# A change to a kernel

A Trainium2 kernel in raw Bass. Each change is traced through the code before it is run; then its result is given, and at the end why.

## The inputs

From the reference program:

~~~python
kernel_name = 'mk_xattn_ffn_d1_seqx_r4_51f25f'
~~~

The reference program's inputs, by name, type and shape:

~~~text
x: float32 [4, 512, 512]
itok_BxS_13_99985: int32 [4, 512]
ctx_2048: float32 [4, 512, 512]
L0_ffn_router_w: float32 [8, 512]
L0_ffn_wg: float32 [8, 512, 512]
L0_ffn_wu: float32 [8, 512, 512]
L0_ffn_wd: float32 [8, 512, 512]
~~~

## The kernel

This version passes the check below. Parts that the changes do not touch are left out, as marked.

~~~python
from contextlib import ExitStack
import concourse.bass as bass
from concourse import mybir
ALU = mybir.AluOpType
ACT = mybir.ActivationFunctionType
X = mybir.AxisListType.X
F32 = mybir.dt.float32
F32R = mybir.dt.float32r
BF16 = mybir.dt.bfloat16
F16 = mybir.dt.float16
I16 = mybir.dt.int16
I32 = mybir.dt.int32
# ... lines 13 to 19 left out
B1 = TILES + E1 - 1
B2 = TILES + E2 - 1
MATS = 3 * E2
# ... lines 23 to 28 left out
ROW = D + 8
RSTD, INV, SCALE, NEG, TOKEN, CUBE = range(D, D + 6)
BEYOND = 1.0e9
EARLY, EARLY_AFTER = 5, 14
# ... lines 33 to 35 left out
RING, ROWS = 5, 3
# ... lines 37 to 40 left out
EXTRA = (21, 22)
ORDER = [m for m in range(MATS) if m not in EXTRA]
ABOVE = 2
assert len(ORDER) == TICKS + ABOVE
X_MATRIX = 19
X_USERS = range(RING - 1, B1, RING)
SUM_PIECES = 4
EXTRA_CUTS = (0, 704, 1376, 2048)
SCALE_PIECES = len(EXTRA_CUTS) - 1
FIRST_PIECE = (3, 11)
EXTRA_SUMS = {FIRST_PIECE[i] + j: (i, j) for i in range(2) for j in range(SUM_PIECES)}
EXTRA_TOTAL = {FIRST_PIECE[i] + SUM_PIECES: i for i in range(2)}
EXTRA_MEAN = {FIRST_PIECE[i] + SUM_PIECES + 1: i for i in range(2)}
EXTRA_SCALES = {FIRST_PIECE[i] + SUM_PIECES + 1 + j: (i, j) for i in range(2) for j in range(SCALE_PIECES)}
EXTRA_CUT = {FIRST_PIECE[i] + SUM_PIECES + 1 + SCALE_PIECES: i for i in range(2)}
def moe_program(nc, x_in, tokens_in, ctx_in, router_in, weights_in, out):
    with ExitStack() as whole:
# ... lines 58 to 64 left out
        ternary = sb("ternary", [P, MATS * K * D], BF16)
# ... lines 66 to 71 left out
        row = [sb(f"row{i}", [P, ROW], F32) for i in range(ROWS)]
# ... lines 73 to 77 left out
        before = sb("before", [P, P], F32)
# ... lines 79 to 108 left out
        abs_sum = sb("abs_sum", [P, 2 * len(ORDER)], F32)
# ... lines 110 to 112 left out
        w_mean = sb("w_mean", [P, MATS], F32)
        w_scale = sb("w_scale", [P, MATS], F32)
# ... lines 115 to 118 left out
        ln2 = [sb(f"ln2_{i}", [P, 5], F32) for i in range(2)]
# ... lines 120 to 124 left out
        store_at = [sb(f"store_at{i}", [P, 1], I32) for i in range(ROWS)]
# ... lines 126 to 133 left out
        early_reached, late_reached = sb("early_reached", [P, E2 + 2], F32), sb("late_reached", [P, RUNS + 2], F32)
        early_delta, late_delta = sb("early_delta", [P, E2 + 2], F32), sb("late_delta", [P, RUNS + 2], F32)
        expert_step = sb("expert_step", [P, RUNS], F32)
        in_run = [sb(f"in_run{i}", [P, RUNS], F32) for i in range(2)]
        picked = [sb(f"picked{i}", [P, RUNS + 2], F32) for i in range(2)]
        slot_block = [sb(f"slot_block{i}", [P, 2], F32) for i in range(2)]
        base = [sb(f"base{i}", [P, 1], I32) for i in range(2)]
        expert2 = [sb(f"expert2_{i}", [P, 1], I32) for i in range(2)]
        bound = sb("bound", [P, E2], I32)
        gu_mean, gud_mean = sb("gu_mean", [P, RUNS], F32), sb("gud_mean", [P, RUNS], F32)
        slot_means = [sb(f"slot_means{i}", [P, 2], F32) for i in range(2)]
        spread = sb("spread", [P, 2 * B2], F32)
        by_slot = [sb("by_slot0", [P, 2 * EARLY], F32), sb("by_slot1", [P, 2 * (B2 - EARLY)], F32)]
        cap_scale, down_size = sb("cap_scale", [P, B2], F32), sb("down_size", [P, B2], F32)
        least_max = sb("least_max", [P, B2], F32)
        out_scale = sb("out_scale", [P, B2], F32)
        fac = [sb(f"fac{i}", [P, 3], F32) for i in range(2)]
        with ExitStack() as inner:
            stack.append(inner)
            h = sb("h", [P, D], F32)
            hT_lo = sb("hT_lo", [P, D], F32R)
            ctx_hi = sb("ctx_hi", [P, E1 * K * D], F32R)
            ctx_lo = sb("ctx_lo", [P, E1 * K * D], F32R)
            stack.pop()
        t8 = [sb(f"t8_{i}", [P, D], I16) for i in range(2)]
        qT = [sb(f"qT{i}", [P, D], BF16) for i in range(2)]
        relu, relu2 = sb("relu", [P, D], F32), sb("relu2", [P, D], F32)
        prod = [sb(f"prod{i}", [P, D], F32) for i in range(2)]
        r8 = sb("r8", [P, D], I16)
        rT = [sb(f"rT{i}", [P, D], BF16) for i in range(2)]
        late_rows = sb("late_rows", [P, (B2 - EARLY) * ROW], F32)
        def spare(matrix, n, dt):
            first = matrix * K * D
            return ternary[:, first:first + n].bitcast(dt)
        row_hot = spare(12, TILES * P, F16).rearrange("p (t r) -> p t r", t=TILES)
# ... lines 169 to 174 stand in the diff
        def staged_of(i):
            return staged_early[i - 2] if i in (2, 3) else staged[i % 2][:, :]
        assert EXTRA[1] == MATS - 2
        extra = ctx_raw[E1 - 1]
        def cols_of(slots, col, n=1):
            if slots[0] < EARLY:
                tile, first = staged[slots[0] // 3], slots[0] % 3
            else:
                tile, first = late_rows, slots[0] - EARLY
            if len(slots) == 1:
                return tile[:, first * ROW + col:first * ROW + col + n]
            three = tile[:, first * ROW:(first + len(slots)) * ROW].rearrange("p (s c) -> p s c", c=ROW)
            return three[:, :, col:col + n]
        hT_ps, pT_ps, x1T_ps, y_ps = bank[0], bank[1], bank[2], bank[3]
        a_ps = [bank[4], bank[5]]
        counts_ps, mean_ps, logits_ps = bank[6][:, 0:E2], bank[6], bank[7]
        tT_ps = bank[0][:, 0:D // 2].bitcast(BF16)
        g_ps, u_ps = [bank[4], bank[3]], [bank[1], bank[2]]
        rT_ps, d_ps = bank[7][:, 0:D // 2].bitcast(BF16), [bank[5], bank[6]]
        router_ps = bank[4][:, 0:E2]
        by_slot_ps = [bank[3][:, 0:2 * EARLY], bank[6][:, 256:256 + 2 * (B2 - EARLY)]]
        def down_bank(b):
            return {B2 - 2: u_ps[1], B2 - 1: g_ps[1]}.get(b, d_ps[b % 2])
        made, token_in, router_landed = sem("made"), sem("token_in"), sem("router_landed")
        iota_read, part_made = sem("iota_read"), sem("part_made")
        consts_ready = sem("consts_ready")
        ctx_in_sem = [sem(f"ctx_in{e}") for e in range(E1)]
        ctx_hi_ready, ctx_lo_ready = sem("ctx_hi_ready"), sem("ctx_lo_ready")
        router_sum_ready, router_mean_ready, centred = (
            sem(n) for n in ("router_sum_ready", "router_mean_ready", "centred"))
        sorting, sort_pe, placing = sem("sorting"), sem("sort_pe"), sem("placing")
        hot_ready, pool_hot_ready = sem("hot_ready"), sem("pool_hot_ready")
        flagged, blocks_hot_ready, pool_hi_ready = sem("flagged"), sem("blocks_hot_ready"), sem("pool_hi_ready")
        table_read, sorted1, experts1_ready, tables1_ready, gathering = (
# ... lines 209 to 213 left out
        dve_part, act_part, cut_ready = sem("dve_part"), sem("act_part"), sem("cut_ready")
# ... lines 215 to 229 left out
        row_out = [sem(f"row_out{i}") for i in range(ROWS)]
# ... lines 231 to 242 left out
        def landed(b):
            return 16 * (b // ROWS + 1)
        def group_of(s):
            return next(i for i, slots in enumerate(GROUPS) if s in slots)
        block = whole.enter_context(nc.Block())
        @block.sync
        def _(sp):
# ... lines 250 to 253 left out
            def load_weights(i):
                if i in (2, 3):
                    sp.dma_start(staged_of(i), weights_in[ORDER[i]]).then_inc(staged_early_in[i - 2], 16)
# ... lines 257 to 261 left out
                sp.dma_start(staged_of(i), weights_in[ORDER[i]]).then_inc(staged_in[i % 2], 16)
# ... lines 263 to 271 left out
            for i in range(4, len(ORDER)):
# ... lines 273 to 276 left out
                if i == FIRST_PIECE[0] + ABOVE + 1:
                    sp.wait_ge(ctx_lo_ready, E1)
                    sp.dma_start(extra, weights_in[EXTRA[0]]).then_inc(extra_in, 16)
                if i == FIRST_PIECE[1] + ABOVE + 1:
                    sp.wait_ge(extra_part, SCALE_PIECES)
                    sp.dma_start(extra, weights_in[EXTRA[1]]).then_inc(extra_in, 16)
# ... lines 283 to 286 left out
            for b in range(EARLY_AFTER - ROWS + 1, EARLY_AFTER + 1):
                sp.wait_ge(row_out[b % ROWS], landed(b))
            for s in range(EARLY):
                if s % 3 == 0:
                    sp.wait_ge(dve_part, len(ORDER) - 1 + s // 3)
                    sp.wait_ge(act_part, len(ORDER) - 1 + s // 3)
# ... lines 293 to 300 left out
            for b in range(B1 - ROWS, B1):
                sp.wait_ge(row_out[b % ROWS], landed(b))
# ... lines 303 to 312 left out
        def _(pool):
# ... lines 314 to 341 left out
            pool.memset(gud_mean[:, 2 * E2:], 1.0).then_inc(made, 1)
            for r in row:
                pool.memset(r[:, CUBE + 1:], 0.0).then_inc(made, 1)
            pool.wait_ge(iota_read, 1)
            pool.memset(part_of_block, 1.0 / P).then_inc(part_made, 1)
            pool.wait_ge(placing, 1)
            wide = [P, TILES, B1]
            for t in range(POOL_TILES):
                pool.tensor_scalar(row_hot[:, t, :], iota16[:, :], place_row[:, t:t + 1], None, ALU.is_equal)\
                    .then_inc(pool_hot_ready, 1)
                if t == 0:
                    pool.wait_ge(flagged, 1)
                    pool.tensor_tensor(block_hot, block_hot, token1[:, :, None].to_broadcast(wide), ALU.mult)\
                        .then_inc(blocks_hot_ready, 1)
            def gather(b):
                if not 0 <= b < B1:
                    return
                if b == RING - 1:
                    pool.wait_ge(ctx_lo_ready, 2)
                if b >= RING:
                    pool.wait_ge(x1_ready, b - RING + 1)
                pool.indirect_dma_start(x[b % RING], None, x_in,
                                        bass.IndirectOffsetOnAxis(ap=gather1[:, b:b + 1], axis=0),
                                        bounds_check=N - 1, oob_is_err=False).then_inc(x_in_sem[b % RING], 16)
            def high_halves(e):
                pool.wait_ge(ctx_lo_ready, e)
                pool.wait_ge(ctx_in_sem[e], 16)
                pool.tensor_copy(ctx_hi[:, e * K * D:(e + 1) * K * D], ctx_raw[e]).then_inc(pool_hi_ready, 1)
            def inverse_deviation(b):
                if not 0 <= b < B1:
                    return
                if b >= 2:
                    pool.wait_ge(p_ready, b - 1)
                pool.wait_ge(var_ready, b + 1)
# ... lines 376 to 387 stand in the diff
                pool.wait_ge(norm2, 7 * b + 3)
                pool.tensor_scalar(r[:, SCALE:SCALE + 1], r[:, INV:INV + 1], r[:, RSTD:RSTD + 1], QMAX,
                                   ALU.min, ALU.mult).then_inc(norm2, 1)
                pool.tensor_scalar(s[:, 4:5], r[:, INV:INV + 1], s[:, 3:4], r[:, RSTD:RSTD + 1],
                                   ALU.mult, ALU.mult).then_inc(norm2, 1)
                pool.wait_ge(norm2, 7 * b + 5)
                pool.tensor_scalar(s[:, 4:5], s[:, 4:5], 1.0, 1.0 / QMAX, ALU.max, ALU.mult).then_inc(norm2, 1)
                pool.wait_ge(norm2, 7 * b + 6)
                pool.tensor_scalar(r[:, CUBE:CUBE + 1], s[:, 4:5], s[:, 4:5], s[:, 4:5],
                                   ALU.mult, ALU.mult).then_inc(norm2, 1)
            def place(b):
                if not 0 <= b < B1:
                    return
                if b >= ROWS:
                    pool.wait_ge(row_out[b % ROWS], landed(b - ROWS))
                pool.wait_ge(index_ready, b + 1)
                pool.tensor_scalar(store_at[b % ROWS][:, :], index_f[b % 2][:, :], pad1[:, b:b + 1], None, ALU.add)\
                    .then_inc(store_at_ready, 1)
            def store(b):
                if not 0 <= b < B1:
                    return
                pool.wait_ge(store_at_ready, b + 1)
                pool.wait_ge(norm2, 7 * b + 7)
                pool.indirect_dma_start(x1_rows, bass.IndirectOffsetOnAxis(ap=store_at[b % ROWS][:, :], axis=0),
                                        row[b % ROWS][:, :], None, bounds_check=SCRATCH_ROWS - 1, oob_is_err=False)\
                    .then_inc(row_out[b % ROWS], 16)
            pool.wait_ge(sorted1, 1)
            gather(0)
            pool.memset(fence[:, :1], 0.0).then_inc(gathering, 1)
            gather(1)
            pool.memset(fence[:, 1:2], 0.0).then_inc(gathering, 1)
            gather(2)
            inverse_deviation(0)
            gather(3)
            inverse_deviation(1)
            high_halves(2)
            gather(4)
            inverse_deviation(2)
            high_halves(3)
            inverse_deviation(3)
            pool.wait_ge(tables1_ready, 1)
            for t in range(TICKS):
                if t >= 2:
                    gather(t + 3)
                quantising(t - 2)
                place(t - 3)
                store(t - 3)
                if t >= 2:
                    inverse_deviation(t + 2)
            def factors_of(group):
                slots = list(GROUPS[group])
                few = slice(slots[0], slots[-1] + 1)
                late = slots[0] >= EARLY
                first, n = (EARLY, B2 - EARLY) if late else (0, EARLY)
                gu, gud = (by_slot[late][:, i * n + slots[0] - first:i * n + slots[-1] + 1 - first, None] for i in (0, 1))
                for s in slots:
                    pool.wait_ge(x1_in[s], 16)
                pool.wait_ge(by_slot_ready, late + 1)
                pool.tensor_tensor(cap_scale[:, few, None], cols_of(slots, CUBE), gu, ALU.mult).then_inc(sizes, 1)
                pool.tensor_tensor(down_size[:, few, None], cols_of(slots, CUBE), gud, ALU.mult).then_inc(sizes, 1)
                pool.wait_ge(sizes, SIZES * group + 1)
                pool.tensor_tensor(least_max[:, few], cap_scale[:, few], minus_one[:, few], ALU.pow).then_inc(sizes, 1)
            def output_scale(b):
                pool.wait_ge(sizes, SIZES * (group_of(b) + 1))
                pool.wait_ge(amax_ready, b + 1)
                pool.tensor_scalar(out_scale[:, b:b + 1], fac[b % 2][:, 0:1], least_max[:, b:b + 1],
                                   down_size[:, b:b + 1], ALU.max, ALU.mult).then_inc(out_scale_ready, 1)
            def scatter(b):
                pool.wait_ge(out_ready, b + 1)
                pool.indirect_dma_start(out, bass.IndirectOffsetOnAxis(ap=cols_of([b], TOKEN).bitcast(I32), axis=0),
# ... lines 458 to 467 stand in the diff
                    output_scale(u - 1)
                if 0 <= u - 4 < B2:
                    scatter(u - 4)
                for group in range(1, len(GROUPS)):
                    if u == GROUPS[group][0] - 1:
                        factors_of(group)
            pool.wait_ge(out_done, 16 * B2)
        @block.scalar
        def _(act):
            act.preload_act_table(ACT.Silu)
            def high_halves(e):
                act.wait_ge(ctx_in_sem[e], 16)
                nc.scalar.activation(ctx_hi[:, e * K * D:(e + 1) * K * D], ctx_raw[e], ACT.Copy)\
                    .then_inc(ctx_hi_ready, 1)
            def sum_abs(i):
                if i >= len(ORDER):
                    return
                m = ORDER[i]
                if m == X_MATRIX:
                    act.wait_ge(x1_ready, X_USERS[-1] + 1)
                if m > EXTRA[1]:
                    act.wait_ge(extra_part, SCALE_PIECES * len(EXTRA))
                if i in (2, 3):
                    act.wait_ge(staged_early_in[i - 2], 16)
                else:
                    act.wait_ge(staged_in[i % 2], 16 * (i // 2 + (i < 2)))
                nc.scalar.activation(ternary[:, m * K * D:(m + 1) * K * D], staged_of(i), ACT.Abs,
                                     accum_out=abs_sum[:, 2 * i:2 * i + 1]).then_inc(abs_ready, 1)
            def scale_part(i):
                m = ORDER[i]
                act.wait_ge(w_scale_ready, i + 1)
                nc.scalar.activation(ternary[:, m * K * D + DVE_COLS:(m + 1) * K * D].bitcast(I16),
                                     staged_of(i)[:, DVE_COLS:], ACT.Copy, scale=w_scale[:, m:m + 1])\
                    .then_inc(act_part, 1)
            def sum_piece(x, j):
                n = K * D // SUM_PIECES
                act.wait_ge(extra_in, 16 * (x + 1))
                if x or j:
                    act.wait_ge(extra_abs_ready, SUM_PIECES * x + j)
                nc.scalar.activation(dump[:, :], extra[:, j * n:(j + 1) * n], ACT.Abs,
                                     accum_out=extra_sum[:, SUM_PIECES * x + j:SUM_PIECES * x + j + 1])\
                    .then_inc(extra_abs_ready, 1)
            def scale_piece(x, j):
                m, first, end = EXTRA[x], EXTRA_CUTS[j], EXTRA_CUTS[j + 1]
                act.wait_ge(extra_scale_ready, x + 1)
                if j == 0:
                    act.wait_ge(extra_abs_ready, SUM_PIECES * (x + 1))
                else:
                    act.wait_ge(extra_part, SCALE_PIECES * x + j)
                nc.scalar.activation(ternary[:, m * K * D + first:m * K * D + end].bitcast(I16),
                                     extra[:, first:end], ACT.Copy, scale=w_scale[:, m:m + 1])\
                    .then_inc(extra_part, 1)
# ... lines 520 to 524 left out
            def square(b):
# ... lines 526 to 530 left out
                nc.scalar.activation(squares[:, :], row[b % ROWS][:, 0:D], ACT.Square,
                                     bias=row[b % ROWS][:, NEG:NEG + 1],
                                     accum_out=ln2[b % 2][:, 1:2]).then_inc(squares_ready, 1)
# ... lines 534 to 576 left out
            def evict_rT(b):
                if not 0 <= b < B2:
                    return
                act.wait_ge(rT_ps_ready, b + 1)
                if b >= 2:
                    act.wait_ge(d_ready, b - 1)
                nc.scalar.activation(rT[b % 2][:, :], rT_ps.bitcast(I16), ACT.Copy).then_inc(rT_ready, 1)
            def copy_by_slot(late):
                act.wait_ge(blocks_ready, late + 1)
                nc.scalar.activation(by_slot[late][:, :], by_slot_ps[late], ACT.Copy).then_inc(by_slot_ready, 1)
            def quantise_prod(b):
                if not 0 <= b < B2:
                    return
                act.wait_ge(r_scale_ready, b + 1)
                if b >= 1:
                    act.wait_ge(rT_ps_ready, b)
                nc.scalar.activation(r8[:, :], prod[b % 2][:, :], ACT.Copy, scale=fac[b % 2][:, 2:3])\
                    .then_inc(r8_ready, 1)
            high_halves(0)
            sum_abs(0)
            high_halves(1)
            sum_abs(1)
            scale_part(0)
            evict_hT(0)
            scale_part(1)
            silu(0)
            evict_hT(1)
            evict_pT(0)
            sum_abs(2)
            silu(1)
            evict_hT(2)
            scale_part(2)
            sum_abs(3)
            for t in range(2, TICKS):
                evict_pT(t - 1)
# ... lines 612 to 619 stand in the diff
                if t == 2:
                    scale_part(3)
                if t < B1:
# ... lines 623 to 635 stand in the diff
            relu_square(1)
            quantise_prod(0)
            evict_tT(3)
            for u in range(2, STEPS):
                relu_square(u)
                if u > 2:
                    evict_tT(u + 1)
                if u == 3:
                    copy_by_slot(1)
                evict_rT(u - 2)
                quantise_prod(u - 1)
        @block.vector
        def _(dve):
            chain = sem("chain")
            count = [0]
            def link(ins):
                count[0] += 1
                ins.then_inc(chain, 1)
                dve.wait_ge(chain, count[0])
            dve.wait_ge(made, 2)
            dve.tensor_copy(iota[:, :], iota_i[:, :])
            dve.tensor_copy(iota16[:, :], iota_i[:, :]).then_inc(iota_read, 1)
            dve.tensor_copy(token1[:, :], token1_i[:, :])
            dve.memset(at_least[:, 0:TILES], 1.0)
            dve.memset(at_least[:, E1 * TILES:], 0.0)
            dve.wait_ge(token_in, 16)
            for e in range(1, E1):
                last = dve.tensor_scalar(at_least[:, e * TILES:(e + 1) * TILES], token_ids[:, :],
                                         float(e * ID_STEP), None, ALU.is_ge)
            link(last)
            link(dve.tensor_tensor(member[:, :], at_least[:, 0:E1 * TILES], at_least[:, TILES:], ALU.subtract))
            m3 = member[:, :].rearrange("p (e t) -> p e t", e=E1)
            blocks, blocks_sum, excess, excess_sum, start, lift, per_expert = (small[:, i, :] for i in range(7))
            blocks = blocks.bitcast(I32)
            count_ps = bank[7][:, 256:256 + E1]
# ... lines 671 to 727 left out
            def low_half(e, part):
                first = part * K * D // 2
                cols = slice(e * K * D + first, e * K * D + first + K * D // 2)
                if part == 0:
                    dve.wait_ge(*((ctx_hi_ready, e + 1) if e < 2 else (pool_hi_ready, e - 1)))
                ins = dve.tensor_tensor(ctx_lo[:, cols], ctx_raw[e][:, first:first + K * D // 2],
                                        ctx_hi[:, cols].bitcast(F32), ALU.subtract)
                if part == 1:
                    ins.then_inc(ctx_lo_ready, 1)
            def mean_of(i):
                m = ORDER[i]
                dve.wait_ge(mean_ready, i + 1)
                dve.tensor_scalar(w_mean[:, m:m + 1], mean_ps[:, 64 + 2 * i:65 + 2 * i], 1.0 / (D * D), EPS,
                                  ALU.mult, ALU.max).then_inc(w_mean_ready, 1)
            def scale_of(i):
                m = ORDER[i]
                dve.wait_ge(w_mean_ready, i + 1)
                dve.reciprocal(w_scale[:, m:m + 1], w_mean[:, m:m + 1]).then_inc(w_scale_ready, 1)
            def scale_part(i):
                m = ORDER[i]
                dve.wait_ge(w_scale_ready, i + 1)
                dve.tensor_scalar(ternary[:, m * K * D:m * K * D + DVE_COLS].bitcast(I16),
                                  staged_of(i)[:, 0:DVE_COLS], w_scale[:, m:m + 1], None, ALU.mult)\
                    .then_inc(dve_part, 1)
            def limit(m):
                cols = slice(m * K * D, (m + 1) * K * D)
                dve.tensor_scalar(ternary[:, cols], ternary[:, cols].bitcast(I16), 1.0, -1.0, ALU.min, ALU.max)\
                    .then_inc(cut_ready, 1)
            def cut(i):
                dve.wait_ge(dve_part, i + 1)
                dve.wait_ge(act_part, i + 1)
                limit(ORDER[i])
# ... lines 760 to 763 left out
            def extra_mean(x, i):
                m = EXTRA[x]
                dve.tensor_scalar(w_mean[:, m:m + 1], mean_ps[:, 65 + 2 * i:66 + 2 * i], 1.0 / (D * D), EPS,
                                  ALU.mult, ALU.max).then_inc(extra_mean_ready, 1)
            def extra_scale(x):
                m = EXTRA[x]
                dve.wait_ge(extra_mean_ready, x + 1)
                dve.reciprocal(w_scale[:, m:m + 1], w_mean[:, m:m + 1]).then_inc(extra_scale_ready, 1)
            def extra_cut(x):
                dve.wait_ge(extra_part, SCALE_PIECES * (x + 1))
                limit(EXTRA[x])
# ... lines 775 to 798 left out
            def hT_rest(b):
                if not 0 <= b < B1:
                    return
                dve.wait_ge(hT_hi_ready, b + 1)
                dve.tensor_tensor(hT_lo[:, :], hT_ps[:, :], hT_hi[:, :].bitcast(F32), ALU.subtract)\
                    .then_inc(hT_lo_ready, 1)
# ... lines 805 to 818 left out
            def residual(b):
# ... lines 820 to 824 left out
                if b >= ROWS:
                    dve.wait_ge(row_out[b % ROWS], landed(b - ROWS))
                dve.scalar_tensor_tensor(row[b % ROWS][:, 0:D], y_ps[:, :], 1.0, x[b % RING], ALU.mult,
                                         ALU.add, accum_out=ln2[b % 2][:, 0:1]).then_inc(x1_ready, 1)
            def negative_mean(b):
# ... lines 830 to 832 left out
                dve.tensor_scalar(row[b % ROWS][:, NEG:NEG + 1], ln2[b % 2][:, 0:1], -1.0 / D, None, ALU.mult)\
                    .then_inc(mean2_ready, 1)
            def largest(b):
                if not 0 <= b < B1:
                    return
                dve.wait_ge(squares_ready, b + 1)
                dve.tensor_scalar(squares[:, :], squares[:, :], 0.0, 1e-37, ALU.max, ALU.max,
                                  accum_out=ln2[b % 2][:, 3:4]).then_inc(largest_ready, 1)
# ... lines 841 to 904 left out
            def early_slots():
                dve.wait_ge(counted, EARLY_AFTER + 1)
# ... lines 907 to 943 left out
            def mean_products():
# ... lines 945 to 948 left out
                dve.wait_ge(w_mean_ready, len(ORDER))
                dve.wait_ge(extra_mean_ready, len(EXTRA))
# ... lines 951 to 1005 left out
            mean_of(0)
            scale_of(0)
            low_half(0, 0)
            moments_of(0)
            aggregate(0)
            normalise(0)
            variance(0)
            mean_of(1)
            scale_of(1)
            low_half(0, 1)
            hT_rest(0)
            low_half(1, 0)
            moments_of(1)
            aggregate(1)
            normalise(1)
            variance(1)
            scale_part(0)
            gate(0)
            hT_rest(1)
            low_half(1, 1)
            scale_part(1)
            pT_rest(0)
            moments_of(2)
            aggregate(2)
            normalise(2)
            variance(2)
            low_half(2, 0)
            gate(1)
            mean_of(2)
            scale_of(2)
            hT_rest(2)
            low_half(2, 1)
            scale_part(2)
            moments_of(3)
            aggregate(3)
# ... lines 1041 to 1056 stand in the diff
                pT_rest(t - 1)
                next(interlude, None)
                normalise(t + 1)
# ... lines 1060 to 1074 stand in the diff
                    mean_of(t + ABOVE)
                    if t in EXTRA_MEAN:
                        extra_mean(EXTRA_MEAN[t], t + ABOVE)
                    scale_of(t + ABOVE)
                    if t in EXTRA_MEAN:
                        extra_scale(EXTRA_MEAN[t])
                    scale_part(t + ABOVE)
# ... lines 1082 to 1097 stand in the diff
                if t in EXTRA_TOTAL:
# ... lines 1099 to 1120 stand in the diff
            product_scale(0)
            quantise(3)
            late = late_slots()
            next(late)
            product_of(1)
            for u in range(2, STEPS):
                next(late, None)
                next(late, None)
                if u > 2:
                    quantise(u + 1)
                next(late, None)
                next(late, None)
                largest_product(u - 1)
                next(late, None)
                product_scale(u - 1)
                next(late, None)
                next(late, None)
                output(u - 4)
                product_of(u)
        @block.tensor
        def _(pe):
            pe.wait_ge(made, 6)
            pe.wait_ge(sorting, 1)
            width = E1 * TILES
            pe.matmul(bank[7][:, 0:width], before[:, :], member[:, :], start=True, stop=False)
            pe.matmul(bank[7][:, 0:width], ones[:, :], earlier[:, :], start=False, stop=True)
            pe.wait_ge(part_made, 1)
            pe.matmul(bank[7][:, 256:256 + E1], part_of_block, small[:, 6, :], start=True,
                      stop=True).then_inc(sort_pe, 1)
            pe.wait_ge(router_sum_ready, 1)
            pe.matmul(router_ps, ones[:, :], router_sum[:, :], start=True, stop=True).then_inc(router_mean_ready, 1)
            pe.wait_ge(blocks_hot_ready, 1)
            for i in range(TILES - POOL_TILES):
                if i == TILES - POOL_TILES - 1:
                    for t in range(POOL_TILES):
# ... lines 1156 to 1186 left out
            def sum_mean(i):
                t = i - ABOVE
                n = 2 if t in EXTRA_MEAN else 1
                pe.wait_ge(abs_ready, i + 1)
                if n == 2:
                    pe.wait_ge(extra_total_ready, EXTRA_MEAN[t] + 1)
                if i >= 1:
                    pe.wait_ge(w_mean_ready, i)
                pe.matmul(mean_ps[:, 64 + 2 * i:64 + 2 * i + n], ones[:, :], abs_sum[:, 2 * i:2 * i + n],
                          start=False, stop=True, skip_group_check=True).then_inc(mean_ready, 1)
# ... lines 1197 to 1232 left out
            def transpose_x1(b):
# ... lines 1234 to 1238 left out
                transpose1(x1T_ps, row[b % ROWS]).then_inc(x1T_ready, 1)
# ... lines 1240 to 1249 left out
            def rank(b):
# ... lines 1251 to 1253 left out
                if b > EARLY_AFTER:
# ... lines 1255 to 1268 left out
            def product2(ps, left, e, kind):
                for k in range(K):
                    last = pe.matmul(ps[:, :], left[:, k * P:(k + 1) * P],
                                     ternary[:, bass.ds(e * (3 * K * D) + (kind * K + k) * D, D)],
                                     start=(k == 0), stop=(k == K - 1))
                return last
            ffn_expert = {}
            def load_ffn_expert(b):
                if not 0 <= b < B2:
                    return
                if b in (0, EARLY):
                    pe.wait_ge(experts2_ready, 1 if b < EARLY else 2)
                ffn_expert[b] = pe.value_load(expert2[b >= EARLY][b:b + 1, 0:1], min_val=0, max_val=E2 - 1)
            def spread_means(late):
                if late:
                    pe.wait_ge(counts_read, 2)
                else:
                    pe.wait_ge(x1_ready, B1)
                pe.wait_ge(spread_ready, late + 1)
                n = 2 * (B2 - EARLY) if late else 2 * EARLY
                pe.matmul(by_slot_ps[late], ones[:, :], spread[:, 0:n], start=True, stop=True).then_inc(blocks_ready, 1)
            def transpose_q(b):
                if not 0 <= b < B2:
                    return
                pe.wait_ge(t8_ready, b + 1)
                if b >= 1:
                    pe.wait_ge(qT_ready, b)
                else:
                    pe.wait_ge(hT_lo_ready, B1)
                transpose2(tT_ps, t8[b % 2]).then_inc(tT_ready, 1)
            def gate_product(b):
                if not 0 <= b < B2:
                    return
                pe.wait_ge(qT_ready, b + 1)
# ... lines 1303 to 1309 stand in the diff
                product2(g_ps[b % 2], qT[b % 2], ffn_expert[b], 0).then_inc(g_ready, 1)
            def up_product(b):
                if not 0 <= b < B2:
                    return
                if b >= 2:
                    pe.wait_ge(prod_ready, b - 1)
                if b == 0:
                    pe.wait_ge(pT_lo_ready, B1)
                if b == 1:
                    pe.wait_ge(x1T_copied, B1)
                product2(u_ps[b % 2], qT[b % 2], ffn_expert[b], 1).then_inc(u_ready, 1)
            def transpose_r(b):
                if not 0 <= b < B2:
                    return
                pe.wait_ge(r8_ready, b + 1)
                if b >= 1:
                    pe.wait_ge(rT_ready, b)
                else:
                    pe.wait_ge(choice_ready, B1)
                transpose2(rT_ps, r8).then_inc(rT_ps_ready, 1)
            def down_product(b):
                if not 0 <= b < B2:
# ... lines 1332 to 1337 stand in the diff
                elif b < B2 - 2:
                    pe.wait_ge(out_ready, b - 1)
                elif b == B2 - 2:
                    pe.wait_ge(prod_ready, B2 - 1)
                else:
                    pe.wait_ge(relu_ready, B2 - 1)
                product2(down_bank(b), rT[b % 2], ffn_expert[b], 2).then_inc(d_ready, 1)
            def warm_up(n):
                for _ in range(n):
                    pe.matmul(bank[3][:, :], iota16[:, :], iota16[:, None, :].to_broadcast([P, K, P]),
                              start=True, stop=True)
            sum_mean(0)
            pe.wait_ge(experts1_ready, 1)
            load_expert(0)
            warm_up(WARM_UP[0])
            sum_mean(1)
            warm_up(WARM_UP[1])
            transpose_h(0)
            warm_up(WARM_UP[2])
            first_product(0)
            load_expert(1)
            transpose_h(1)
            transpose_p(0)
            first_product(1)
            load_expert(2)
            transpose_h(2)
            sum_mean(2)
# ... lines 1365 to 1372 stand in the diff
                    sum_mean(3)
                rank(t - 3)
                transpose_x1(t - 2)
                transpose_h(t + 1)
                if t < B1:
                    sum_mean(t + ABOVE)
                second_product(t - 1)
                if t == B1:
                    transpose_q(0)
# ... lines 1382 to 1387 stand in the diff
            transpose_q(1)
            spread_means(0)
            logits(B1 - 1)
            count_in(B1 - 2)
            up_product(0)
            load_ffn_expert(1)
            rank(B1 - 1)
            gate_product(1)
            transpose_q(2)
            count_in(B1 - 1)
            up_product(1)
            load_ffn_expert(2)
            gate_product(2)
            transpose_q(3)
            up_product(2)
            load_ffn_expert(3)
            transpose_r(0)
            for u in range(3, B2):
                gate_product(u)
                up_product(u)
                load_ffn_expert(u + 1)
                transpose_q(u + 1)
                if u == 3:
                    spread_means(1)
                transpose_r(u - 2)
                down_product(u - 3)
            transpose_r(B2 - 2)
            down_product(B2 - 3)
            down_product(B2 - 2)
            transpose_r(B2 - 1)
            down_product(B2 - 1)
def kernel(x, itok_BxS_13_99985, ctx_2048, L0_ffn_router_w, L0_ffn_wg, L0_ffn_wu, L0_ffn_wd):
    import numpy as np
    import concourse.bacc as bacc
# ... lines 1422 to 1427 left out
    arrays = {
# ... lines 1429 to 1432 left out
        "weight_chunks": chunked(np.stack([wg, wu, wd], axis=1).reshape(MATS, D, D)),
# ... lines 1434 to 1441 left out
~~~

## The check

Each version is built for the chip and then run in the instruction-level simulator with its race detector on. The run must end, and the outputs must be finite and agree with the reference within bounds. A version can fail by a data race, a semaphore race, a deadlock, NaN or inf, wrong values, a read of memory that it has not written, or a refusal by the build. The simulator fills memory that was never written with NaN and refuses most reads of bytes that still belong to an earlier tile. The race detector takes semaphore waits and drains, with what follows from them, as order. Queue order serves between TensorE's matmuls and transposes, except in the row-tile case below; on another engine it does not order a compute instruction's write after an earlier compute instruction's read, whatever the distance. It also counts as data races, when nothing orders them, two engines on one PSUM bank and 32-partition quadrant, reads included; two matmuls from different row tiles of one tiling mode into one bank and quadrant; and two Pool instructions in which different Q7 cores both read or both write the same 16 partitions, the cores being counted from each operand's start partition. A wait on an engine's compute instruction covers its earlier compute instructions. Most reads of SBUF or PSUM bytes last written under another tensor's name are refused, padding included.

## Change 1, to the kernel above

~~~diff
--- before.py
+++ after.py
@@ -169,6 +169,7 @@
         block_hot = spare(13, TILES * B1, F16).rearrange("p (t b) -> p t b", t=TILES)
         ones_wide = spare(14, 2 * E1 * TILES, F32)
         ctx_raw = [spare(16 + 2 * e, 2 * K * D, F32) for e in range(E1)]
+        assert ORDER[-1] % 3 == 2
         staged_early = [spare(8, 2 * K * D, F32), spare(10, 2 * K * D, F32)]
         x.append(spare(X_MATRIX, 2 * D, F32))
         assert ORDER[X_MATRIX] == X_MATRIX and (B1 - 1) % RING < RING - 1 and X_USERS[-1] + 2 < X_MATRIX - ABOVE
@@ -376,12 +377,19 @@
                 pool.tensor_tensor(rstd1[b % 2][:, :], var_eps[b % 2][:, :], half_powers[:, 0:1], ALU.pow)\
                     .then_inc(rstd1_ready, 1)
             def quantising(b):
+                deviation_of(b)
+                steps_of(b)
+            def deviation_of(b):
                 if not 0 <= b < B1:
                     return
                 s, r = ln2[b % 2], row[b % ROWS]
                 pool.wait_ge(squares_ready, b + 1)
                 pool.tensor_scalar(s[:, 2:3], s[:, 1:2], 1e-10 / D, 1e-10 * EPS, ALU.mult, ALU.add).then_inc(norm2, 1)
                 pool.tensor_copy(r[:, TOKEN:TOKEN + 1].bitcast(I32), gather1[:, b:b + 1]).then_inc(norm2, 1)
+            def steps_of(b):
+                if not 0 <= b < B1:
+                    return
+                s, r = ln2[b % 2], row[b % ROWS]
                 pool.wait_ge(norm2, 7 * b + 1)
                 pool.wait_ge(largest_ready, b + 1)
                 pool.tensor_tensor(r[:, RSTD:INV + 1], s[:, 2:4], half_powers[:, :], ALU.pow).then_inc(norm2, 1)
@@ -458,10 +466,11 @@
                                         cols_of([b], 0, D), None, bounds_check=N - 1, oob_is_err=False)\
                     .then_inc(out_done, 16)
             place(B1 - 2)
+            deviation_of(B1 - 1)
+            store(B1 - 2)
             factors_of(0)
-            quantising(B1 - 1)
+            steps_of(B1 - 1)
             place(B1 - 1)
-            store(B1 - 2)
             store(B1 - 1)
             for u in range(STEPS):
                 if 0 <= u - 1 < B2:
@@ -612,8 +621,6 @@
                 if t == 2:
                     sum_abs(2 + ABOVE)
                 square(t - 2)
-                if t == B1:
-                    scale_part(t + ABOVE)
                 silu(t)
                 evict_x1T(t - 2)
                 evict_hT(t + 1)
@@ -623,13 +630,15 @@
                     scale_part(t + ABOVE)
                 if t in EXTRA_SCALES:
                     scale_piece(*EXTRA_SCALES[t])
-                sum_abs(t + 1 + ABOVE)
+                if t != B1 - 1:
+                    sum_abs(min(t, B1 - 1) + 1 + ABOVE)
                 if t in EXTRA_SUMS:
                     sum_piece(*EXTRA_SUMS[t])
             evict_tT(0)
             square(B1 - 1)
             evict_x1T(B1 - 1)
             evict_tT(1)
+            scale_part(B1 + ABOVE)
             copy_by_slot(0)
             relu_square(0)
             evict_tT(2)
@@ -1041,16 +1050,12 @@
             variance(3)
             early, factors = early_slots(), mean_products()
             for t in range(2, TICKS):
-                interlude = {EARLY_AFTER + 4: early, B1: factors}.get(t, iter(()))
+                interlude = early if t == EARLY_AFTER + 4 else iter(())
                 residual(t - 2)
                 top_logits(t - 3)
                 negative_mean(t - 2)
-                if t == B1:
-                    mean_of(t + ABOVE)
                 next(interlude, None)
                 choice(t - 3)
-                if t == B1:
-                    scale_of(t + ABOVE)
                 next(interlude, None)
                 one_hot(t - 3)
                 next(interlude, None)
@@ -1060,15 +1065,14 @@
                 if t == 2:
                     mean_of(3)
                     scale_of(3)
+                    low_half(3, 0)
                 next(interlude, None)
+                largest(t - 2)
                 if t == B1:
                     quantise(0)
-                largest(t - 2)
                 next(interlude, None)
                 if t == 2:
                     scale_part(3)
-                if t == B1:
-                    scale_part(t + ABOVE)
                 next(interlude, None)
                 gate(t)
                 if t < B1:
@@ -1082,16 +1086,15 @@
                 next(interlude, None)
                 row_index(t - 3)
                 next(interlude, None)
+                hT_rest(t + 1)
+                next(interlude, None)
                 moments_of(t + 2)
-                next(interlude, None)
-                hT_rest(t + 1)
                 next(interlude, None)
                 aggregate(t + 2)
                 variance(t + 2)
                 for _ in interlude:
                     pass
                 if t == 2:
-                    low_half(3, 0)
                     low_half(3, 1)
                 if 5 <= t < 9:
                     cut(t - 5)
@@ -1099,22 +1102,31 @@
                     extra_total(EXTRA_TOTAL[t], t + 1 + ABOVE)
                 if t in EXTRA_CUT:
                     extra_cut(EXTRA_CUT[t])
-                if 2 < t <= B1 - 2:
+                if 2 < t != B1 - 1:
                     cut(t + ABOVE - 1)
-                if t >= B1 - 2:
+                if t == B1 - 2:
                     cut(t + ABOVE)
             residual(B1 - 1)
             negative_mean(B1 - 1)
             quantise(1)
+            mean_of(B1 + ABOVE)
+            scale_of(B1 + ABOVE)
+            next(factors)
             top_logits(B1 - 2)
+            next(factors)
             choice(B1 - 2)
+            next(factors)
             one_hot(B1 - 2)
+            for _ in factors:
+                pass
             largest(B1 - 1)
             row_index(B1 - 2)
+            scale_part(B1 + ABOVE)
             top_logits(B1 - 1)
             choice(B1 - 1)
             one_hot(B1 - 1)
             quantise(2)
+            cut(B1 + ABOVE)
             product_of(0)
             row_index(B1 - 1)
             largest_product(0)
@@ -1303,7 +1315,7 @@
                 if b >= 2:
                     pe.wait_ge(relu_ready, b - 1)
                 if b == 0:
-                    pe.wait_ge(cut_ready, MATS)
+                    pe.wait_ge(cut_ready, MATS - 1)
                     pe.wait_ge(p_ready, B1)
                 if b == 1:
                     pe.wait_ge(by_slot_ready, 1)
@@ -1332,6 +1344,7 @@
                     return
                 pe.wait_ge(rT_ready, b + 1)
                 if b == 0:
+                    pe.wait_ge(cut_ready, MATS)
                     pe.wait_ge(p_ready, B1 - 1)
                 elif b == 1:
                     pe.wait_ge(by_slot_ready, 2)
@@ -1365,8 +1378,6 @@
             second_product(0)
             for t in range(2, TICKS):
                 transpose_p(t - 1)
-                if t == B1:
-                    sum_mean(t + ABOVE)
                 first_product(t)
                 load_expert(t + 1)
                 if t == 2:
@@ -1382,6 +1393,7 @@
                     load_ffn_expert(0)
                 logits(t - 2)
                 count_in(t - 3)
+            sum_mean(B1 + ABOVE)
             transpose_x1(B1 - 1)
             gate_product(0)
             rank(B1 - 2)
~~~

### Trace

1. The diff, in order.
   - An assert on `ORDER[-1] % 3`.
   - Pool: `quantising` is split into `deviation_of` and `steps_of`. In the tail, `deviation_of(B1 - 1)` and `store(B1 - 2)` go before `factors_of(0)`, touching `ln2`, `row`, `norm2`, `row_out`.
   - ACT: the last `sum_abs` moves a tick later, and the last `scale_part` moves after `evict_tT(1)`.
   - DVE: the last `mean_of`, `scale_of`, `scale_part`, `cut` and the `factors` generator move into the tail. `low_half(3, 0)` goes earlier. `largest` is swapped with `quantise(0)`, and `hT_rest` with `moments_of`. The `cut` schedule changes.
   - PE: `gate_product(0)` waits `cut_ready` MATS - 1 and `down_product(0)` waits MATS. The last `sum_mean` (bank 6) moves after the loop.

2. Constants. `EXTRA[1] == MATS - 2` with 22 gives MATS = 24 and E2 = 8. ORDER has 22 entries, so TICKS = 20. `X_USERS`, the `next(late)` tail and `range(2, TICKS)` with `t == B1` fit B1 = 19, B2 = 23. ORDER is 0..20, 23, so `ORDER[21]` = 23 and 23 % 3 = 2: the down matrix of expert 7. The assert holds.

3. ACT sums. At t=2 `sum_abs(4)` and `sum_abs(5)` run; t=17 gives `sum_abs(20)`; t=18 is skipped; t=19 gives `min(19, 18) + 3` = 21. Each index occurs once. `sum_abs(21)` writes matrix 23, whose bytes are the back half of `extra` (`spare(22, ...)`). Its wait `extra_part` 6 is met by the `EXTRA_SCALES` ticks 16, 17, 18, earlier on ACT. `staged_in[1]` needs 160: loads 1, 5, 7, ..., 21 number 10. It agrees.

4. The chain for i = 21. `sum_mean(21)` waits `abs_ready` 22 and `w_mean_ready` 21, and 19 is not in `EXTRA_MEAN` (8, 16). `mean_of(21)` waits `mean_ready` 22, then `scale_of(21)`. ACT and DVE `scale_part(21)` both wait `w_scale_ready` 22, so neither overwrites matrix 23 before the Abs dump has finished. `cut(21)` waits both parts at 22.

5. Does some cut go missing or twice? Ticks 5..8 give 0..3; ticks 3..17 give 4..18; t=17 adds 19; t=18 gives none; t=19 gives 20; the tail gives 21. `extra_cut` runs at 11 and 19. At the end of t=19 the count is 21 + 2 = 23; the tail makes 24.

6. Can a product read matrix 23 uncut? The 23 increments that precede `cut(21)` on DVE are all the other matrices. `gate_product(0)` waits 23; gate and up take kinds 0 and 1, at most matrices 21 and 22. Kind 2 is first read by `down_product(0)`, which now has `pe.wait_ge(cut_ready, MATS)`; later downs follow it on PE. Closed, for run-time experts of any value.

7. Bank 6. `mean_of(21)` reads it on DVE; which PE writes could overlap? After `sum_mean(21)` come `transpose_x1(18)` (bank 2) and `gate_product(0)` (bank 4), then `rank(17)`. Rank's waits are left out, but its input comes from `one_hot(17)` or `choice(17)`, both after `mean_of(21)` on DVE; a wait on either covers the read. The Trainium skill says two engines on one bank and quadrant collide whatever the addresses, so this order matters.

8. On the other side, `sum_mean(21)` now follows `count_in(16)`. If `row_index(16)` reads the counts in bank 6, `count_in(16)` adding to them must already be ordered after that read, and PE order carries this to `sum_mean(21)`. Its waits are in left-out lines. The result column 106 is written once, with `start=False`, as before; the skill's accumulate-or-overwrite rule sees the same bit history there, since no other printed matmul writes that column.

9. Staged tiles. SP loads slots 0..2 into `staged[0]` after 21 parts, and slots 3, 4 into `staged[1]` after 22. `scale_part(21)` reads `staged[1]`, so the delayed part is guarded. `quantise(1)` before it needs only `staged[0]`. Could group 0 of `factors_of(0)` include slot 3? `staged` holds 2048 columns and ROW is 520, so a group there has at most three slots.

10. Deadlock around the tail.
    - PE: `sum_mean(21)` needs ACT's t=19. `gate_product(0)` needs 23 cuts and `qT`. `rank(17)` needs DVE's `one_hot(17)`. `transpose_q(1)` needs `quantise(1)`. `spread_means(0)` needs `factors`.
    - DVE before the end of `factors` needs `logits(17)` from t=19 and `sum_mean(21)`, both earlier on PE than `rank(17)`.
    - ACT: `square(18)` needs `negative_mean(18)`; `evict_tT(1)` needs `transpose_q(1)`; `scale_part(21)` needs `scale_of(21)`; then `copy_by_slot(0)`.
    - DVE `cut(21)` needs ACT's `scale_part(21)`, which needs `rank(17)` and nothing DVE does later than `one_hot(17)`. `top_logits(18)` needs `logits(18)`, after `spread_means(0)`. No cycle.

11. Pool. `place(17)` needs `row_index(17)`; `deviation_of(18)` needs `squares_ready` 19; neither needs `by_slot`. `store(17)` waits `norm2` 126 = 7 × 18, reached by `steps_of(17)`. `deviation_of(18)` adds 127 and 128 on the same engine, after those, so the threshold still means the same instruction. `steps_of(18)` waits 127, then 129, 131, 132; `store(18)` waits 133. All agree.

12. `deviation_of(18)` writes `ln2[0]` column 2, last read by `steps_of(16)`; Pool's wait at 7·17+6 in between covers that. It writes `row[0]` TOKEN; `residual(18)` had waited for `store(15)`, and `squares_ready` 19 carries it. `store(17)` reads `row[2]` and `store_at[2]`, untouched by the moved code.

13. DVE order changes. `low_half(3, 0)` waits `pool_hi_ready` 2. Pool's `high_halves(3)` waits `ctx_lo_ready` 3, from `low_half(2, 1)` before the loop, so no cycle; part 1 still follows and alone increments. `hT_rest(t + 1)` before `moments_of(t + 2)` depends on `normalise(t + 1)`, issued earlier; only `inverse_deviation(t + 2)` follows variance. The `largest`/`quantise(0)` swap waits on `square(17)`, which does not need `quantise(0)`.

14. `next(factors)` without a default needs three yields; the body is left out in part. The old schedule advanced it at many points, and nothing printed shows fewer.

15. Weighing. No fault was followed to a failure. The riskiest access is the gate and up products running while matrix 23 is still being written; the kinds they read, and `pe.wait_ge(cut_ready, MATS)` in `down_product(0)`, close it. Left-out waits in `rank`, `count_in` and `mean_products` leave some doubt. The forecast is a pass.

Verdict before the run: it passes the check (chance of passing: 85 in 100).

### Result

The version passed the check. It also gave the right result on a Trainium2 chip.

## Why change 1 passed

A near version deadlocked:

~~~text
DeadlockException: Deadlock detected!
simulate(): machine quiescent with 8 timeline(s) still parked — deadlock:
  Core 0: ACT waits for an instruction of its own.
  Core 0: ACT is stuck at I-1768 (EventSemaphore, just before kernel.py:495): extra_part (Sem144) is 5 and must be >= 6. ACT I-1782 (Activation, kernel.py:518) would add 1, but comes 9 instructions after this wait, on the same engine.
  Core 0: PL is stuck at I-1103 (TensorScalarPtr, kernel.py:384): squares_ready (Sem168) is 17 and must be >= 18. ACT I-1776 (Activation, kernel.py:532) would add 1, but comes 5 instructions after I-1768, where ACT is stuck; 1 more instruction would add to it.
[cut]
~~~

From that version to this one (the hunks that bear on the fault; 12 others are left out):

~~~diff
--- before.py
+++ after.py
@@ -619,21 +627,17 @@
                 if t == 2:
                     scale_part(3)
-                if t == B1 - 1:
-                    sum_abs(t + 1 + ABOVE)
+                if t < B1:
                     scale_part(t + ABOVE)
-                elif t == B1:
-                    scale_piece(*EXTRA_SCALES[B1 - 1])
-                    scale_part(t + ABOVE)
-                else:
-                    scale_part(t + ABOVE)
-                    if t in EXTRA_SCALES:
-                        scale_piece(*EXTRA_SCALES[t])
-                    sum_abs(t + 1 + ABOVE)
-                    if t in EXTRA_SUMS:
-                        sum_piece(*EXTRA_SUMS[t])
+                if t in EXTRA_SCALES:
+                    scale_piece(*EXTRA_SCALES[t])
+                if t != B1 - 1:
+                    sum_abs(min(t, B1 - 1) + 1 + ABOVE)
+                if t in EXTRA_SUMS:
+                    sum_piece(*EXTRA_SUMS[t])
             evict_tT(0)
             square(B1 - 1)
             evict_x1T(B1 - 1)
             evict_tT(1)
+            scale_part(B1 + ABOVE)
             copy_by_slot(0)
             relu_square(0)
~~~

The change moves the last `sum_abs`, and its place on ACT is where it could most easily have stuck. Matrix 23 lies in the back half of `extra`. So `sum_abs(21)` first waits `extra_part` for `SCALE_PIECES * len(EXTRA)` = 6, which protects the extra matrix until all its pieces are scaled. Those increments come from `scale_piece`, also on ACT. The rule, from the code and the message: a wait cannot be met by an instruction queued behind it on its own engine.

In the near version `sum_abs(t + 1 + ABOVE)` stood at `t == B1 - 1`. Pieces had run at t = 16 and 17, making 3 + 2 = 5. The sixth, `scale_piece(*EXTRA_SCALES[B1 - 1])`, came only at `t == B1`. The message says exactly this: `extra_part` is 5, needs 6, and I-1782 follows the wait on ACT. Pool is a consequence: it needs `squares_ready` 18, from I-1776, also behind I-1768.

Here `scale_piece(*EXTRA_SCALES[t])` runs at 16, 17 and 18. `if t != B1 - 1:` skips the sum at 18, and `min(t, B1 - 1)` makes it `sum_abs(21)` at 19. The later chain still ends at `pe.wait_ge(cut_ready, MATS)` before the first down product.

The trace in hindsight. Step 3 decided it: the wait for 6 is met by ticks 16, 17 and 18, earlier on ACT. That is the order the near version broke, although step 15 ranks another access as riskiest.

Step 8 is false in "no other printed matmul writes that column". `down_product(b)` for odd b from 1 to 19 writes `ps[:, :]` of `d_ps[1]`, which is `bank[6]`, column 106 included. Those writes come later on PE, so the conclusion stands.

Steps 7, 8 and 10 leaned on left-out waits of `rank`, `count_in` and `row_index`, and step 14 on the unprinted body of `mean_products`. The passing run settles for the checker that no race, deadlock or missing yield arises there. The chip run shows a right result.

To carry over. When a step with a semaphore wait is moved to another loop trip, list which engine makes the increments; for those made on the waiting engine itself, check that every one needed is issued before the wait in its queue.
